# A change to a kernel

A Trainium2 kernel in raw Bass. Each change is traced through the code before it is run; then its result is given, and at the end why.

## The inputs

From the reference program:

~~~python
kernel_name = 'mk_lm_tower_d2_tok_ids4096_r4_d88e54'
~~~

The reference program's inputs, by name, type and shape:

~~~text
x: int32 [2, 1024]
L0_tok_W: float32 [1024, 4100]
L0_tok_b: float32 [1024]
L0_attn_w_down: float32 [128, 1024]
L0_attn_b_down: float32 [128]
L0_attn_w_up: float32 [1024, 128]
L0_attn_b_up: float32 [1024]
L0_attn_gate1: float32 []
L0_attn_hy_in_w: float32 [552, 128]
L0_attn_hy_conv_w: float32 [288, 1, 7]
L0_attn_hy_conv_b: float32 [288]
L0_attn_hy_dt_bias: float32 [4]
L0_attn_hy_A_log: float32 [4]
L0_attn_hy_D: float32 [4]
L0_attn_hy_fcD_w: float32 [4, 256]
L0_attn_hy_norm_w: float32 [256]
L0_attn_hy_out_w: float32 [128, 256]
L0_ffn_base_W: float32 [1024, 1024]
L0_ffn_router_W: float32 [8, 1024]
L0_ffn_lora_A: float32 [8, 1024, 16]
L0_ffn_lora_B: float32 [8, 16, 1024]
L1_attn_W_in: float32 [4096, 1024]
L1_attn_conv_w: float32 [2048, 4]
L1_attn_conv_b: float32 [2048]
L1_attn_Wx: float32 [96, 2048]
L1_attn_dt_ln_w: float32 [64]
L1_attn_b_ln_w: float32 [16]
L1_attn_c_ln_w: float32 [16]
L1_attn_Wdt: float32 [2048, 64]
L1_attn_dt_bias: float32 [2048]
L1_attn_A: float32 [2048, 16]
L1_attn_D_param: float32 [2048]
L1_attn_W_out: float32 [1024, 2048]
L1_ffn_ternary: int8 [1024, 1024]
L1_ffn_scales: float32 [8192]
~~~

## The kernel

This version passes the check below. Parts that the changes do not touch are left out, as marked.

~~~python
import concourse.bass as bass
from concourse import mybir
from contextlib import ExitStack
P = 128
FP = mybir.dt.float32
I32 = mybir.dt.int32
U32 = mybir.dt.uint32
ALU = mybir.AluOpType
ACT = mybir.ActivationFunctionType
HID = 1024
TOK = 2048
ROW = 1024
KT = HID // P
BANK = 512
LN_EPS = 1e-5
ORDER = 4
VOC1 = HID + 1
DIN = 256
DST = 16
TAP_NOW, TAP_BEFORE = 6, 5
EXPERTS, RANK = 8, 16
ER = EXPERTS * RANK
LORA_SCALE = 2.0
CHUNKS = 4
HALF = 256
LN_EXP = "natural_log_exp_and_others"
C_ROW0 = 32
class Steps:
    def __init__(self, engine, sem):
        self.engine, self.sem, self.at, self.reg = engine, sem, 0, None
    def value(self):
        return self.at if self.reg is None else self.reg + self.at
    def link(self, instruction):
        self.mark(instruction)
        self.wait()
    def mark(self, instruction):
        instruction.then_inc(self.sem, 1)
        self.at += 1
    def wait(self):
        self.engine.wait_ge(self.sem, self.value())
def apart(engine, sem):
    engine.sem_inc(sem, 1)
def identity(nc, pool, tile, sem):
    nc.gpsimd.memset(tile, 0.0).then_inc(sem, 1)
    pool.wait_ge(sem, 1)
    nc.gpsimd.affine_select(out=tile, in_=tile, compare_op=ALU.not_equal, fill=1.0, base=0,
                            pattern=[[-1, P]], channel_multiplier=1).then_inc(sem, 1)
def layer0(nc, a, h_dram):
    with ExitStack() as ctx:
        def sb(name, shape, dt=FP):
            return ctx.enter_context(nc.sbuf_tensor(name, shape, dt))
        def sem(name):
            return ctx.enter_context(nc.semaphore(name))
# ... lines 54 to 79 left out
        H = sb("l0_H", [P, 2, 4, HID])
        X = sb("l0_X", [P, 2, HID])
# ... lines 82 to 95 left out
        BC = Bs
        sp = sb("l0_sp", [P, 2, BANK])
# ... lines 98 to 110 left out
        ps = ctx.enter_context(nc.psum_tensor("l0_ps", [P, 8, BANK], FP))
# ... lines 112 to 153 left out
        s_up = sem("l0_up")
# ... lines 155 to 166 left out
        def group(q, last):
            return q // 2, q % 2, (4 + q) % 8 if q < 4 or last else (5, 0)[q % 2]
        def rows(c, tt):
            return h_dram[bass.ds(c * HALF + ((tt // 2) * ROW + (tt % 2) * P), P), :]
# ... lines 171 to 211 left out
            def gather(c, tt):
                pool.wait_ge(s_emb_free, c * 4 + (tt + 1))
                nc.gpsimd.tensor_copy(idx_now[:, tt, :], idx[:, c * 2 + 8 * (tt // 2) + tt % 2, :]).then_inc(s_now, 1)
                pool.wait_ge(s_now, c * 4 + (tt + 1))
                for k in range(ORDER):
                    nc.gpsimd.indirect_dma_start(
                        out=emb[:, tt % 2, k, :], out_offset=None, in_=a["tok_W"],
                        in_offset=bass.IndirectOffsetOnAxis(ap=idx_now[:, tt, k:k + 1], axis=0))\
                        .then_inc(s_emb[tt % 2], 16)
            def up_base(c, tt):
                h = H[:, c % 2, tt, :]
                if c == 0 and tt == 0:
                    pool.wait_ge(s_w, 16 * 11)
                pool.wait_ge(s_x, c * 8 + (tt + 1))
                nc.gpsimd.tensor_tensor(h, h, X[:, tt % 2, :], ALU.add).then_inc(s_hx, 1)
                pool.wait_ge(s_hx, c * 4 + (tt + 1))
                nc.gpsimd.tensor_tensor(h, h, up_b[:], ALU.add).then_inc(s_hb, 1)
# ... lines 229 to 241 left out
            def transposes(tt, base):
                pe.wait_ge(s_x, base + tt + 1)
                for h in range(2):
                    for q in range(4):
                        k = 4 * h + q
                        ins = nc.tensor.transpose(ps[:, 2 * tt + h, P * q:P * q + P],
                                                  X[:, tt % 2, P * k:P * k + P], ident[:])
                    ins.then_inc(s_xt, 1)
            def product(out, parts):
                for n, (lhsT, rhs) in enumerate(parts):
                    ins = nc.tensor.matmul(out, lhsT, rhs, start=(n == 0), stop=(n == len(parts) - 1))
                return ins
            def mixture(q, last=False):
                tt, h, bank = group(q, last)
                product(ps[:, bank, :], [(xTb[:, k, P * tt:P * tt + P], w_base[:, k, BANK * h:BANK * h + BANK])
                                         for k in range(KT)]
                        + [(midT[:, tt, :], w_lora_b[:, BANK * h:BANK * h + BANK])]).then_inc(s_base, 1)
# ... lines 259 to 343 left out
            def inverse_std(tt, base):
                act.wait_ge(s_var, base + tt + 1)
                step.link(nc.scalar.activation(lnv[:, tt:tt + 1], mv[:, tt, 1:2], ACT.Ln, bias=eps[:]))
                nc.scalar.activation(rstd[:, tt:tt + 1], lnv[:, tt:tt + 1], ACT.Exp, scale=-0.5).then_inc(s_rstd, 1)
            def transposed(tt, base, xT):
                for h in range(2):
                    act.wait_ge(s_xt, base + (2 * tt + h + 1))
                    nc.scalar.activation(xT[:, 4 * h:4 * h + 4, P * tt:P * tt + P],
                                         ps[:, 2 * tt + h, :].rearrange("p (k t) -> p k t", t=P), ACT.Copy)\
                        .then_inc(s_xT, 1)
            def embedded(c):
                inverse_std(0, c * 8)
                for tt in range(1, 4):
                    inverse_std(tt, c * 8)
                    transposed(tt - 1, c * 16, xTa)
                transposed(3, c * 16, xTa)
# ... lines 360 to 423 left out
            def mean_var(tt, src):
                for h in range(2):
                    ins = nc.vector.bn_stats(stats[:, tt, h, :], src[:, tt, BANK * h:BANK * h + BANK])
                step.link(ins)
                apart(dve, s_apart_dve)
                nc.vector.bn_aggr(mv[:, tt, :], stats[:, tt, :, :]).then_inc(s_var, 1)
            def normalise(tt, base, src):
                if base + tt >= 2:
                    dve.wait_ge(s_xt, 2 * (base + tt - 1))
                dve.wait_ge(s_rstd, base + tt + 1)
                ts_(X[:, tt % 2, :], src[:, tt, :], mv[:, tt, 0:1], rstd[:, tt:tt + 1], ALU.subtract, ALU.mult)\
                    .then_inc(s_x, 1)
# ... lines 436 to 448 left out
            def mixed(c, q):
                tt, h, bank = group(q, c == CHUNKS - 1)
                half = H[:, c % 2, tt, BANK * h:BANK * h + BANK]
                dve.wait_ge(s_base, c * 8 + q + 1)
                tt_(half, ps[:, bank, :], half, ALU.add).then_inc(s_h2, 1)
# ... lines 454 to 540 left out
FR = mybir.dt.float32r
DI = 2048
DT = DI // P
NS = 16
DT_RANK = 64
B_ROW, C_ROW, SSM = 64, 96, 112
TAPS = 4
RMS_EPS = 1e-6
UNITS = TOK // BANK
COLS = TAPS + 3 + NS
CONV_B, DT_B, D_P, A_0 = TAPS, TAPS + 1, TAPS + 2, TAPS + 3
HB, DL, YB, UB, GB = 0, 4, 5, 6, 7
SX = 6
OUT_ORDER = (2, 3, 0, 1)
OVER_H = 24
REP = 5
FOLDED = (0, 2, 4)
CONV_AT = (0, 2, 5, 6)
DELTA_AT = (3, 4)
PROJECT_AT = (0, 4, 8, 10, 12, 14, 16, 16, 16)
ORDER_Y = (1, 0, 3, 2, 5, 4, 6, 7)
def layer1(nc, a, h_dram, y_dram, out):
    with ExitStack() as ctx:
        def sb(name, shape, dt=FP):
            return ctx.enter_context(nc.sbuf_tensor(name, shape, dt))
        def sem(name):
            return ctx.enter_context(nc.semaphore("l1_" + name))
# ... lines 568 to 577 left out
        halo = sb("l1_halo", [P, DT, TAPS - 1])
# ... lines 579 to 585 left out
        s3 = sb("l1_s3", [P, 4, BANK])
        spl = sb("l1_spl", [P, BANK])
        up = sb("l1_up", [P, TAPS - 1 + BANK])
        acc = sb("l1_acc", [P, 2, BANK])
        stats = sb("l1_stats", [P, 8, 2, 6])
        mv = sb("l1_mv", [P, 8, 2])
        lnv = sb("l1_lnv", [P, 8])
        rstd = sb("l1_rstd", [P, 8])
        ps = ctx.enter_context(nc.psum_tensor("l1_ps", [P, 8, BANK], FP))
        slab_at = -(-nc.sbuf_base // 32) * 32
        slab = sb("l1_slab", [P, 20 * HID + 16])
        def at(name, offset, shape, dt=FP, base=slab_at):
            return nc.alloc_sbuf_tensor_at("l1_" + name, shape, dt, offset=base + offset)
        KB = 1024
        rep = at("rep", 0, [P, 2 * NS, BANK])
        dBu = at("dBu", 64 * KB, [P, 2, 4, BANK])
        H = at("H", 48 * KB, [P, 4, HID])
# ... lines 603 to 605 left out
        wh = at("wh", 0, [P, 2, HID], FR)
        wl = at("wl", 8 * KB, [P, 2, HID], FR)
# ... lines 608 to 620 left out
        delta, du = s3[:, 0:2, :], s3[:, 2:4, :]
        def column(j, n):
            return cols[:, bass.ds(j, 1), n:n + 1].rearrange("p a n -> p (a n)")
        def tile(t, j):
            return t[:, bass.ds(j, 1), :].rearrange("p a n -> p (a n)")
        def slice3(t, j):
            return t[bass.ds(j, 1), :, :].rearrange("a p n -> p (a n)")
        s_const = sem("const")
        s_w = sem("weights")
# ... lines 630 to 644 left out
        s_up = sem("up_in")
        s_edge = sem("edge")
        s_conv = sem("conv")
        s_u = sem("u_s")
        s_sg = sem("sg_s")
# ... lines 650 to 662 left out
        s_spl = sem("spl_s")
        s_delta = sem("delta")
# ... lines 665 to 670 left out
        s_sum = sem("sum")
        s_yt = sem("yt")
        s_y = sem("y")
        s_ys = sem("ys")
        s_fin = [sem(f"fin{n}") for n in range(2)]
        s_hi = sem("hi")
        s_lo = sem("lo")
        s_po = sem("po")
# ... lines 679 to 689 left out
        def rows(dram, K, t):
            return dram[K * BANK + t * P:K * BANK + (t + 1) * P, :]
        def norms_before(K):
            return 4 * (min(K + 2, UNITS) + K)
        def tiles(engine, body, first, last):
            for j in range(first):
                body(j, j % 2, j, False)
            with engine.Fori(0, (last - first) // 2) as jj:
                for par in range(2):
                    body(jj * 2 + (first + par), (first + par) % 2, first, False)
            for j in range(last, DT):
                body(j, j % 2, first, j == DT - 1)
        @block.sync
        def _(sp):
            for dst, name in ((cols, "cols"), (ln_w, "ln_w")):
                sp.dma_start(dst[:], a[name]).then_inc(s_w, 16)
            def norm_loads(K, before, tiles_=range(4)):
                for t in tiles_:
                    if t >= 2:
                        sp.wait_ge(s_xt, 2 * (before + t - 1))
                    sp.dma_start(Hn[:, t % 2, :], rows(h_dram, K, t)).then_inc(s_hn[t % 2], 16)
            def w_u(K, i):
                sp.dma_start(ring[:, 0, :], slice3(a["w_in"], i)).then_inc(s_winu, 16)
            def w_g(K, i):
                sp.dma_start(ring[:, 1, :], slice3(a["w_in"], i + DT)).then_inc(s_wing, 16)
# ... lines 715 to 725 left out
            for K in range(UNITS):
# ... lines 727 to 734 left out
                def tile_transfers(j, par, early, last, K=K, more=more):
                    m = K * DT + j
                    if early >= 1:
                        sp.wait_ge(s_y, m)
                        sp.dma_start(slice3(y_dram, m - 1), tile(u, j - 1)).then_inc(s_ys, 16)
                    if last is not True and not (isinstance(j, int) and j >= DT - 2):
                        sp.wait_ge(s_dl, m + 2)
                        sp.dma_start(w_dt[:], slice3(a["w_dt"], j + 2)).then_inc(s_wdt, 16)
                    if more and early >= 1:
                        sp.wait_ge(s_pu, m + DT)
                        w_u(K + 1, j)
                        sp.wait_ge(s_pg, m + DT)
                        w_g(K + 1, j)
                tiles(sp, tile_transfers, 4, 14)
                sp.wait_ge(s_y, K * DT + DT)
                sp.dma_start(slice3(y_dram, K * DT + DT - 1), tile(u, DT - 1)).then_inc(s_ys, 16)
                for j in range(DT):
                    sp.wait_ge(s_ys, 16 * (K * DT + j + 1))
                    if j >= 2:
                        sp.wait_ge(s_lo, K * DT + j - 1)
                    sp.dma_start(yr[:, j % 2, :], y_dram[K * DT + j, :, :]).then_inc(s_fin[j % 2], 16)
                    sp.dma_start(wr[:, j % 4, :], a["w_out"][j, :, :]).then_inc(s_fin[j % 2], 16)
                    if j % 4 == 1:
                        t = j // 4
                        sp.dma_start(H[:, t, :], rows(h_dram, K, t)).then_inc(s_hl, 16)
                def tern_loads(k, K=K):
                    if k >= 2:
                        sp.wait_ge(s_wf, K * KT + k - 1)
                    sp.dma_start(tern[:, k % 2, :].bitcast(I32), a["tern"][k, :, :]).then_inc(s_tern[k % 2], 16)
                    sp.dma_start(srow[:, k % 2, :], a["scales"][k, :].partition_broadcast(P)).then_inc(s_tern[k % 2], 16)
# ... lines 765 to 795 left out
                def gated(j, K=K):
                    pool.wait_ge(s_yt, K * DT + j + 2)
                    nc.gpsimd.tensor_tensor(tile(u, j), tile(u, j), tile(sg, j), ALU.mult).then_inc(s_y, 1)
                def fold(j, n, K=K):
                    p = FOLDED[n]
                    pool.wait_ge(s_g, (K * DT + j) * 8 + (p + 3))
                    nc.gpsimd.tensor_tensor(g[:, p % 4, 0, :], g[:, p % 4, 0, :], g[:, p % 4, 1, :], ALU.add)\
                        .then_inc(s_gs, 1)
# ... lines 804 to 822 left out
        def _(pe):
            pe.sem_inc(s_sum, 8)
            pe.wait_ge(s_const, 11)
            def transposes(t, src, x_done):
                pe.wait_ge(s_x, x_done)
                for h in range(2):
                    for q in range(4):
                        k = 4 * h + q
                        ins = nc.tensor.transpose(ps[:, 2 * t + h, P * q:P * q + P],
                                                  src[:, t % 2, P * k:P * k + P], ident[:])
                    ins.then_inc(s_xt, 1)
            def product(out_, parts):
                for n, (lhsT, rhs) in enumerate(parts):
                    ins = nc.tensor.matmul(out_, lhsT, rhs, start=(n == 0), stop=(n == len(parts) - 1))
                return ins
            def project_step(K, i, s):
                m = K * DT + i
                slot, bank, k = (0, UB, s) if s < KT else (1, GB, s - KT)
                if s == 0:
                    pe.wait_ge(s_winu, m * 16 + 16)
                    pe.wait_ge(s_up, m + 1)
                if s == KT:
                    pe.wait_ge(s_wing, m * 16 + 16)
                    pe.wait_ge(s_sg, m + 1)
                ins = nc.tensor.matmul(ps[:, bank, :], ring[:, slot, P * k:P * k + P], xT[:, k, :],
                                       start=(k == 0), stop=(k == KT - 1))
                if k == KT - 1:
                    ins.then_inc((s_pu, s_pg)[slot], 1)
            def dt_product(K, j):
                m = K * DT + j
                pe.wait_ge(s_wdt, m * 16 + 16)
                if not (K == 0 and isinstance(j, int) and j == 0):
                    pe.wait_ge(s_delta, m)
                product(ps[:, DL, :], [(w_dt[:], ssm[0:DT_RANK, :])]).then_inc(s_dl, 1)
# ... lines 857 to 869 left out
            def dt_b_c(K):
                w = w_x if K else w_x0
                pe.wait_ge(s_wx, K * 16 + 16)
                pe.wait_ge(s_u, K * DT + DT + 1)
                product(ps[0:SSM, SX, :], [(w[:, j, :], u[:, j, :]) for j in range(DT)]).then_inc(s_ssm, 1)
            def mean_squares(K):
                pe.wait_ge(s_sqr, K + 1)
                product(ps[0:SSM, SX + 1, :], [(block1[:], sqr[:])]).then_inc(s_ms, 1)
            dt_b_c(0)
            mean_squares(0)
            for K in range(UNITS):
# ... lines 881 to 893 left out
                def y_sums(j, par, early, last, K=K, more=more):
                    m = K * DT + j
                    for at_, p in enumerate(ORDER_Y):
# ... lines 897 to 903 left out
                        if p in FOLDED:
                            pe.wait_ge(s_gs, m * len(FOLDED) + (FOLDED.index(p) + 1))
                        else:
                            pe.wait_ge(s_g, m * 8 + (p + 3))
# ... lines 908 to 912 left out
                if more:
                    for s in range(2 * KT):
                        project_step(K + 1, DT - 1, s)
                pe.wait_ge(s_yt, K * DT + DT + 1)
                if more:
                    pe.wait_ge(s_up, (K + 2) * DT + 1)
                    pe.wait_ge(s_sg, (K + 2) * DT + 1)
                def split_products(parts, w, first, last):
                    for t in range(4):
                        xh_, xl_ = parts(t)
                        for n, (l, r) in enumerate(((xh_, 0), (xh_, 1), (xl_, 0))):
                            for h in range(2):
                                ins = nc.tensor.matmul(ps[:, 2 * t + h, :], l, w[r][:, BANK * h:BANK * h + BANK],
                                                       start=(first and n == 0), stop=(last and n == 2))
                    return ins
                for j in range(DT):
                    pe.wait_ge(s_lo, K * DT + j + 1)
                    split_products(lambda t: (yh[:, j % 2, P * t:P * t + P], yl[:, j % 2, P * t:P * t + P]),
                                   (wh[:, j % 2, :], wl[:, j % 2, :]), j == 0, j == DT - 1).then_inc(s_po, 1)
                if more:
                    pe.wait_ge(s_h3, K * 4 + 1)
                    dt_b_c(K + 1)
# ... lines 935 to 959 left out
        def _(act):
# ... lines 961 to 967 left out
            def inverse_std(t, done):
                act.wait_ge(s_var, done)
                step.link(nc.scalar.activation(lnv[:, t:t + 1], mv[:, t, 1:2], ACT.Ln, bias=eps5[:]))
                nc.scalar.activation(rstd[:, t:t + 1], lnv[:, t:t + 1], ACT.Exp, scale=-0.5).then_inc(s_rstd, 1)
            def transposed(t, dst, done):
                for h in range(2):
                    act.wait_ge(s_xt, done + 2 * t + h + 1)
                    nc.scalar.activation(dst[:, 4 * h:4 * h + 4, P * t:P * t + P],
                                         ps[:, 2 * t + h, :].rearrange("p (k t) -> p k t", t=P), ACT.Copy)\
                        .then_inc(s_xT, 1)
            def softplus(K, j, part):
                if part == 0:
                    act.wait_ge(s_dl, K * DT + j + 1)
                    step.link(nc.scalar.activation(spl[:], ps[:, DL, :], ACT.Abs, bias=column(j, DT_B)))
                elif part == 1:
                    step.link(nc.scalar.activation(spl[:], spl[:], ACT.Exp, scale=-1.0))
                else:
                    nc.scalar.activation(spl[:], spl[:], ACT.Ln, bias=1.0).then_inc(s_spl, 1)
            def take_u(K, i):
                m = K * DT + i
                act.wait_ge(s_pu, m + 1)
                act.wait_ge(s_edge, m + 1)
                nc.scalar.activation(up[:, TAPS - 1:], ps[:, UB, :], ACT.Copy).then_inc(s_up, 1)
            def silu_gate(K, i):
                m = K * DT + i
                act.wait_ge(s_pg, m + 1)
                if K:
                    act.wait_ge(s_y, m - DT + 1)
                nc.scalar.activation(tile(sg, i), ps[:, GB, :], ACT.Silu).then_inc(s_sg, 1)
            def silu_u(K, i):
                m = K * DT + i
                act.wait_ge(s_conv, m + 1)
                if K:
                    act.wait_ge(s_ys, (m - DT + 1) * 16)
                nc.scalar.activation(tile(u, i), acc[:, 0, :], ACT.Silu, bias=column(i, CONV_B)).then_inc(s_u, 1)
            nc.scalar.preload_act_table_set(LN_EXP)
            for t in range(4):
                inverse_std(t, t + 1)
                transposed(t, xh, 0)
            def high_weights(i, slot):
                act.wait_ge((s_winu, s_wing)[slot], 16 * i + 16)
                nc.scalar.activation(wh[:, slot, :], ring[:, slot, :], ACT.Copy).then_inc(s_wh[slot], 1)
            def project_0(i, more):
                take_u(0, i)
                if more:
                    high_weights(i + 1, 0)
                silu_gate(0, i)
                if more:
                    high_weights(i + 1, 1)
                silu_u(0, i)
            high_weights(0, 0)
            high_weights(0, 1)
            nc.scalar.preload_act_table(ACT.Silu)
            with act.Fori(0, DT - 1) as i:
                project_0(i, True)
            project_0(DT - 1, False)
            nc.scalar.preload_act_table_set(LN_EXP)
            for t in range(4):
                inverse_std(t, 4 + t + 1)
                transposed(t, xT, 8)
            def inverse_rms(K):
                act.wait_ge(s_ssm, K + 1)
                nc.scalar.activation(sqr[:], ps[0:SSM, SX, :], ACT.Square).then_inc(s_sqr, 1)
                act.wait_ge(s_ms, K + 1)
                step.link(nc.scalar.activation(rr[:], ps[0:SSM, SX + 1, :], ACT.Ln, scale=rlen[:], bias=eps6[0:SSM, :]))
                nc.scalar.activation(rr[:], rr[:], ACT.Exp, scale=-0.5).then_inc(s_rr, 1)
            inverse_rms(0)
            for K in range(UNITS):
                more = K + 1 < UNITS
                act.wait_ge(s_ssmn, K + 1)
                if K:
                    act.wait_ge(s_fl, K * KT)
                nc.scalar.activation(sh[:], ssm[:], ACT.Copy).then_inc(s_sh, 1)
                for part in range(3):
                    softplus(K, 0, part)
                for n in range(0, 2 * NS, 2):
                    act.wait_ge(s_bp, K * 2 * NS + n + 1)
                    if K and n == OVER_H:
                        act.wait_ge(s_out, K * 64)
                    nc.scalar.activation(rep[:, n, :], ps[:, REP + n % 3, :], ACT.Copy).then_inc(s_repa, 1)
                def decays(j, par, early, last, K=K, more=more):
                    m = K * DT + j
                    act.wait_ge(s_delta, m + 1)
                    for n in range(NS):
                        if n % 2 == 0:
                            act.wait_ge(s_g, m * 8 + (n // 2 + 1))
                        nc.scalar.activation(ps[:, HB + n % 4, :], delta[:, par, :], ACT.Exp, scale=column(j, A_0 + n))\
                            .then_inc(s_dA, 1)
                        if n == 3 and more and early >= 2:
                            if early >= 3:
                                silu_u(K + 1, j - 3)
                            silu_gate(K + 1, j - 2)
                            nc.scalar.preload_act_table_set(LN_EXP)
                        if 4 <= n < 7 and not last:
                            softplus(K, j + 1, n - 4)
                        if n == 13 and more and early >= 1:
                            take_u(K + 1, j - 1)
                for j in range(4):
                    decays(j, j % 2, j, False)
                at_, pairs = step.at, 5
                with act.Fori(0, pairs) as jj:
                    step.reg = jj * 4
                    for par in range(2):
                        decays(jj * 2 + (4 + par), par, 4, False)
                assert step.at == at_ + 4
                step.reg, step.at = None, at_ + 4 * pairs
                decays(DT - 2, 0, 4, False)
                decays(DT - 1, 1, 4, True)
                def high(j, K=K):
                    act.wait_ge(s_fin[j % 2], K * 256 + (j // 2) * 32 + 32)
                    if j >= 2:
                        act.wait_ge(s_po, K * DT + j - 1)
                    elif K:
                        act.wait_ge(s_pf, K * KT)
                    nc.scalar.activation(yh[:, j % 2, :], yr[:, j % 2, :], ACT.Copy)
                    nc.scalar.activation(wh[:, j % 2, :], wr[:, j % 4, :], ACT.Copy).then_inc(s_hi, 1)
                if more:
                    silu_u(K + 1, DT - 3)
                    silu_gate(K + 1, DT - 2)
                    take_u(K + 1, DT - 1)
                    silu_u(K + 1, DT - 2)
                high(0)
                high(1)
                if more:
                    silu_gate(K + 1, DT - 1)
                    silu_u(K + 1, DT - 1)
                nc.scalar.preload_act_table_set(LN_EXP)
                for j in range(2, DT):
                    high(j)
# ... lines 1097 to 1120 left out
        def _(dve):
# ... lines 1122 to 1128 left out
            def mean_var(t, src):
                for h in range(2):
                    ins = nc.vector.bn_stats(stats[:, t, h, :], src[:, BANK * h:BANK * h + BANK])
                step.link(ins)
                nc.vector.bn_aggr(mv[:, t, :], stats[:, t, :, :]).then_inc(s_var, 1)
            def project_norm(K, v0, tiles_=range(4)):
                for t in tiles_:
                    dve.wait_ge(s_hn[t % 2], K * 32 + (t // 2) * 16 + 16)
                    mean_var(t, Hn[:, t % 2, :])
                    dve.wait_ge(s_rstd, v0 + t + 1)
                    ts_(Hn[:, t % 2, :], Hn[:, t % 2, :], mv[:, t, 0:1], rstd[:, t:t + 1], ALU.subtract, ALU.mult)\
                        .then_inc(s_x, 1)
            def normalise_dt_b_c(K):
                dve.wait_ge(s_sqr, K + 1)
                ts_(raw[:], ps[0:SSM, SX, :], ln_w[:], None, ALU.mult).then_inc(s_raw, 1)
                dve.wait_ge(s_raw, K + 1)
                dve.wait_ge(s_rr, K + 1)
                tt_(ssm[:], raw[:], rr[:], ALU.mult).then_inc(s_ssmn, 1)
            def edge(K, i):
                if K % 2:
                    nc.vector.tensor_copy(up[:, 0:TAPS - 1], tile(halo, i)).then_inc(s_edge, 1)
                else:
                    nc.vector.memset(up[:, 0:TAPS - 1], 0.0).then_inc(s_edge, 1)
            def conv(K, i, part, last=False):
                m = K * DT + i
                if part == 0:
                    dve.wait_ge(s_up, m + 2)
                    dve.wait_ge(s_edge, m + 1)
                    step.mark(ts_(acc[:, 1, :], up[:, 0:BANK], column(i, 0), None, ALU.mult))
                elif part < TAPS - 1:
                    step.wait()
                    step.mark(stt(acc[:, 1, :], up[:, part:part + BANK], column(i, part), acc[:, 1, :], ALU.mult, ALU.add))
                else:
                    if K % 2 == 0:
                        nc.vector.tensor_copy(tile(halo, i), up[:, BANK:BANK + TAPS - 1])
                    step.wait()
                    dve.wait_ge(s_u, m + 1)
                    stt(acc[:, 0, :], up[:, 3:3 + BANK], column(i, 3), acc[:, 1, :], ALU.mult, ALU.add).then_inc(s_conv, 1)
                    if not last:
                        edge(K, i + 1)
            def make_delta(K, j, par, part):
                m = K * DT + j
                if part == 0:
                    dve.wait_ge(s_spl, m + 1)
                    step.mark(ts_(delta[:, par, :], ps[:, DL, :], column(j, DT_B), 0.0, ALU.add, ALU.max))
                else:
                    step.wait()
                    tt_(delta[:, par, :], delta[:, par, :], spl[:], ALU.add).then_inc(s_delta, 1)
            def finish_y(K, j):
                m = K * DT + j
                dve.wait_ge(s_sum, m * 8 + 16)
                stt(tile(u, j), tile(u, j), column(j, D_P), ps[:, YB, :], ALU.mult, ALU.add).then_inc(s_yt, 1)
            def low(dst, src, high, sem_):
                tt_(dst, src, high.bitcast(FP), ALU.subtract).then_inc(sem_, 1)
            def low_ssm(K):
                dve.wait_ge(s_sh, K + 1)
                low(sl[:], ssm[:], sh[:], s_sl)
            def low_tiles(x0, ts=range(4)):
                for t in ts:
                    for h in range(2):
                        dve.wait_ge(s_xT, x0 + 2 * t + h + 1)
                        part = lambda x: x[:, 4 * h:4 * h + 4, P * t:P * t + P]
                        low(part(xl), ps[:, 2 * t + h, :].rearrange("p (k t) -> p k t", t=P), part(xh), s_xl)
            def low_weights(i, slot):
                dve.wait_ge(s_wh[slot], i + 1)
                low(wl[:, slot, :], ring[:, slot, :], wh[:, slot, :], s_wl[slot])
            project_norm(0, 0)
            low_weights(0, 0)
            low_weights(0, 1)
            low_tiles(0)
            edge(0, 0)
            at_, per = step.at, TAPS - 1
            with dve.Fori(0, DT - 1) as i:
                step.reg = i * per
                low_weights(i + 1, 0)
                for part in range(TAPS):
                    conv(0, i, part)
                low_weights(i + 1, 1)
            step.reg, step.at = None, at_ + per * (DT - 1)
            for part in range(TAPS):
                conv(0, DT - 1, part, last=True)
            project_norm(1, 4)
            normalise_dt_b_c(0)
            for K in range(UNITS):
                more = K + 1 < UNITS
                hf = K % 2
                if K == 0:
                    low_ssm(0)
                make_delta(K, 0, 0, 0)
                make_delta(K, 0, 0, 1)
                for n in range(1, 2 * NS, 2):
                    dve.wait_ge(s_bp, K * 2 * NS + n + 1)
                    if K and n == OVER_H + 1:
                        dve.wait_ge(s_out, K * 64)
                    nc.vector.tensor_copy(rep[:, n, :], ps[:, REP + n % 3, :]).then_inc(s_repd, 1)
                dve.wait_ge(s_repa, K * NS + NS)
                if more:
                    edge(K + 1, 0)
                def scan_tile(j, par, early, last, K=K, more=more, hf=hf):
                    m = K * DT + j
                    def scan(n):
                        dve.wait_ge(s_dA, m * NS + (n + 1))
                        if n % 4 == 0:
                            dve.wait_ge(s_dBu, m * 4 + (n // 4 + 1))
                        init = state[:, bass.ds(j, 1), n:n + 1].rearrange("p a n -> p (a n)") if hf else 0.0
                        nc.vector.tensor_tensor_scan(ps[:, HB + n % 4, :], ps[:, HB + n % 4, :],
                                                     dBu[:, (n // 4) % 2, n % 4, :], init, ALU.mult, ALU.add)\
                            .then_inc(s_scan, 1)
                    for p in range(8):
                        scan(2 * p)
                        scan(2 * p + 1)
                        if p == 1 and early >= 1:
                            finish_y(K, j - 1)
                        if p in CONV_AT and more and early >= 2:
                            conv(K + 1, j - 2, CONV_AT.index(p))
                        if p in DELTA_AT and not last:
                            make_delta(K, j + 1, 1 - par, DELTA_AT.index(p))
                        dve.wait_ge(s_sum, m * 8 + (ORDER_Y.index((p + 4) % 8) + 1 + (8 if p >= 4 else 0)))
                        dve.wait_ge(s_scan, m * NS + (2 * p + 2 + 8))
                        h2 = ps[:, HB + 2 * (p % 2):HB + 2 * (p % 2) + 2, :]
                        if hf == 0:
                            nc.vector.tensor_copy(state[:, bass.ds(j, 1), 2 * p:2 * p + 2],
                                                  h2[:, :, BANK - 1:BANK].rearrange("p n a -> p a n"))
                        tt_(g[:, p % 4, :, :], h2, rep[:, NS + 2 * p:NS + 2 * p + 2, :], ALU.mult).then_inc(s_g, 1)
                for j in range(4):
                    scan_tile(j, j % 2, j, False)
                at_, pairs = step.at, 5
                per = 2 * (1 + (TAPS - 1 if more else 0))
                with dve.Fori(0, pairs) as jj:
                    step.reg = jj * per
                    for par in range(2):
# ... lines 1260 to 1263 left out
                scan_tile(DT - 1, 1, 4, True)
                finish_y(K, DT - 1)
                if more:
                    for i in (DT - 2, DT - 1):
                        for part in range(TAPS):
                            conv(K + 1, i, part, last=(i == DT - 1))
                for j in range(DT):
                    if j >= 2:
                        dve.wait_ge(s_po, K * DT + j - 1)
                    dve.wait_ge(s_hi, K * DT + j + 1)
                    tt_(yl[:, j % 2, :], yr[:, j % 2, :], yh[:, j % 2, :].bitcast(FP), ALU.subtract)
                    low(wl[:, j % 2, :], wr[:, j % 4, :], wh[:, j % 2, :], s_lo)
                dve.wait_ge(s_po, K * DT + DT)
                dve.wait_ge(s_hl, K * 64 + 64)
                for t in (3, 0, 1, 2):
# ... lines 1279 to 1315 left out
def layouts(x, L0_tok_W, L0_tok_b, L0_attn_w_down, L0_attn_b_down, L0_attn_w_up, L0_attn_b_up, L0_attn_gate1,
# ... lines 1317 to 1320 left out
    P, DIN, DST, HD = 128, 256, 16, 64
    def k_tiles(w_t):
        return w_t.reshape(-1, P, w_t.shape[1]).transpose(1, 0, 2)
    def channels(v):
        return v.reshape((-1, P) + v.shape[1:]).swapaxes(0, 1)
# ... lines 1326 to 1339 left out
    def apart(v):
        return np.concatenate([v[:DST], np.zeros_like(v[:DST]), v[DST:]])
# ... lines 1342 to 1350 left out
    conv = np.concatenate([L0_attn_hy_conv_w[:, 0, :], L0_attn_hy_conv_b[:, None]], axis=1)
# ... lines 1352 to 1354 left out
def layouts1(L1_attn_W_in, L1_attn_conv_w, L1_attn_conv_b, L1_attn_Wx, L1_attn_dt_ln_w, L1_attn_b_ln_w,
# ... lines 1356 to 1358 left out
    P, DI, NS, RANK = 128, 2048, 16, 64
    f = L1_attn_W_in.dtype
    def channels(v):
        return v.reshape(-1, P, v.shape[1]).swapaxes(0, 1)
    def rows_padded(w):
        return np.concatenate([w[:RANK + NS], np.zeros((NS,) + w.shape[1:], f), w[RANK + NS:]], axis=0)
# ... lines 1365 to 1375 left out
def tower(nc, a, out):
    h_dram = nc.dram_tensor("residual", (TOK, HID), FP).ap()
    layer0(nc, a, h_dram)
    y_dram = nc.dram_tensor("gated_y", (UNITS * DT, P, BANK), FP).ap()
    layer1(nc, a, h_dram, y_dram, out)
def kernel(**inputs):
# ... lines 1382 to 1387 left out
    a = {name: nc.dram_tensor(f"in_{name}", v.shape, mybir.dt.from_np(v.dtype), kind="ExternalInput").ap()
         for name, v in arrays.items()}
    out = nc.dram_tensor("out", (TOK, HID), FP, kind="ExternalOutput").ap()
# ... lines 1391 to 1394 left out
~~~

## The check

Each version is built for the chip and then run in the instruction-level simulator with its race detector on. The run must end, and the outputs must be finite and agree with the reference within bounds. A version can fail by a data race, a semaphore race, a deadlock, NaN or inf, wrong values, a read of memory that it has not written, or a refusal by the build. The simulator fills memory that was never written with NaN and refuses most reads of bytes that still belong to an earlier tile.

## Change 1, to the kernel above

~~~diff
--- before.py
+++ after.py
@@ -555,9 +555,9 @@
 OVER_H = 24
 REP = 5
 FOLDED = (0, 2, 4)
-CONV_AT = (0, 2, 5, 6)
-DELTA_AT = (3, 4)
-PROJECT_AT = (0, 4, 8, 10, 12, 14, 16, 16, 16)
+CONV_AT = (4, 5, 6)
+DELTA_AT = 3
+PROJECT_AT = (0, 8, 8, 10, 12, 14, 16, 16, 16)
 ORDER_Y = (1, 0, 3, 2, 5, 4, 6, 7)
 def layer1(nc, a, h_dram, y_dram, out):
     with ExitStack() as ctx:
@@ -586,7 +586,6 @@
         s3 = sb("l1_s3", [P, 4, BANK])
         spl = sb("l1_spl", [P, BANK])
         up = sb("l1_up", [P, TAPS - 1 + BANK])
-        acc = sb("l1_acc", [P, 2, BANK])
         stats = sb("l1_stats", [P, 8, 2, 6])
         mv = sb("l1_mv", [P, 8, 2])
         lnv = sb("l1_lnv", [P, 8])
@@ -623,6 +622,8 @@
             return cols[:, bass.ds(j, 1), n:n + 1].rearrange("p a n -> p (a n)")
         def tile(t, j):
             return t[:, bass.ds(j, 1), :].rearrange("p a n -> p (a n)")
+        def acc_bank(K):
+            return UB if K else YB
         def slice3(t, j):
             return t[bass.ds(j, 1), :, :].rearrange("a p n -> p (a n)")
         s_const = sem("const")
@@ -671,7 +672,7 @@
         s_sum = sem("sum")
         s_yt = sem("yt")
         s_y = sem("y")
-        s_ys = sem("ys")
+        s_ys = [sem(f"ys{n}") for n in range(2)]
         s_fin = [sem(f"fin{n}") for n in range(2)]
         s_hi = sem("hi")
         s_lo = sem("lo")
@@ -736,7 +737,7 @@
                     m = K * DT + j
                     if early >= 1:
                         sp.wait_ge(s_y, m)
-                        sp.dma_start(slice3(y_dram, m - 1), tile(u, j - 1)).then_inc(s_ys, 16)
+                        sp.dma_start(slice3(y_dram, m - 1), tile(u, j - 1)).then_inc(s_ys[1 - par], 16)
                     if last is not True and not (isinstance(j, int) and j >= DT - 2):
                         sp.wait_ge(s_dl, m + 2)
                         sp.dma_start(w_dt[:], slice3(a["w_dt"], j + 2)).then_inc(s_wdt, 16)
@@ -747,9 +748,9 @@
                         w_g(K + 1, j)
                 tiles(sp, tile_transfers, 4, 14)
                 sp.wait_ge(s_y, K * DT + DT)
-                sp.dma_start(slice3(y_dram, K * DT + DT - 1), tile(u, DT - 1)).then_inc(s_ys, 16)
+                sp.dma_start(slice3(y_dram, K * DT + DT - 1), tile(u, DT - 1)).then_inc(s_ys[1], 16)
                 for j in range(DT):
-                    sp.wait_ge(s_ys, 16 * (K * DT + j + 1))
+                    sp.wait_ge(s_ys[j % 2], 16 * (K * (DT // 2) + j // 2 + 1))
                     if j >= 2:
                         sp.wait_ge(s_lo, K * DT + j - 1)
                     sp.dma_start(yr[:, j % 2, :], y_dram[K * DT + j, :, :]).then_inc(s_fin[j % 2], 16)
@@ -840,7 +841,7 @@
                 slot, bank, k = (0, UB, s) if s < KT else (1, GB, s - KT)
                 if s == 0:
                     pe.wait_ge(s_winu, m * 16 + 16)
-                    pe.wait_ge(s_up, m + 1)
+                    pe.wait_ge(s_u, m + 1)
                 if s == KT:
                     pe.wait_ge(s_wing, m * 16 + 16)
                     pe.wait_ge(s_sg, m + 1)
@@ -913,22 +914,27 @@
                 if more:
                     for s in range(2 * KT):
                         project_step(K + 1, DT - 1, s)
-                pe.wait_ge(s_yt, K * DT + DT + 1)
-                if more:
-                    pe.wait_ge(s_up, (K + 2) * DT + 1)
-                    pe.wait_ge(s_sg, (K + 2) * DT + 1)
-                def split_products(parts, w, first, last):
+                def split_products(parts, w, first, last, free=None):
                     for t in range(4):
+                        if free:
+                            free(t)
                         xh_, xl_ = parts(t)
                         for n, (l, r) in enumerate(((xh_, 0), (xh_, 1), (xl_, 0))):
                             for h in range(2):
                                 ins = nc.tensor.matmul(ps[:, 2 * t + h, :], l, w[r][:, BANK * h:BANK * h + BANK],
                                                        start=(first and n == 0), stop=(last and n == 2))
                     return ins
+                def scan_banks_free(t, K=K, more=more):
+                    if t == YB // 2:
+                        pe.wait_ge(s_yt, K * DT + DT + 1)
+                    if t == UB // 2 and more:
+                        pe.wait_ge(s_u, (K + 2) * DT + 1)
+                        pe.wait_ge(s_sg, (K + 2) * DT + 1)
                 for j in range(DT):
                     pe.wait_ge(s_lo, K * DT + j + 1)
                     split_products(lambda t: (yh[:, j % 2, P * t:P * t + P], yl[:, j % 2, P * t:P * t + P]),
-                                   (wh[:, j % 2, :], wl[:, j % 2, :]), j == 0, j == DT - 1).then_inc(s_po, 1)
+                                   (wh[:, j % 2, :], wl[:, j % 2, :]), j == 0, j == DT - 1,
+                                   scan_banks_free if j == 0 else None).then_inc(s_po, 1)
                 if more:
                     pe.wait_ge(s_h3, K * 4 + 1)
                     dt_b_c(K + 1)
@@ -975,31 +981,40 @@
                     nc.scalar.activation(dst[:, 4 * h:4 * h + 4, P * t:P * t + P],
                                          ps[:, 2 * t + h, :].rearrange("p (k t) -> p k t", t=P), ACT.Copy)\
                         .then_inc(s_xT, 1)
-            def softplus(K, j, part):
+            def softplus(K, j, par, part):
                 if part == 0:
                     act.wait_ge(s_dl, K * DT + j + 1)
+                    step.mark(nc.scalar.activation(delta[:, par, :], ps[:, DL, :], ACT.Relu, bias=column(j, DT_B)))
+                elif part == 1:
                     step.link(nc.scalar.activation(spl[:], ps[:, DL, :], ACT.Abs, bias=column(j, DT_B)))
-                elif part == 1:
+                elif part == 2:
                     step.link(nc.scalar.activation(spl[:], spl[:], ACT.Exp, scale=-1.0))
                 else:
-                    nc.scalar.activation(spl[:], spl[:], ACT.Ln, bias=1.0).then_inc(s_spl, 1)
+                    nc.scalar.activation(ps[:, DL, :], spl[:], ACT.Ln, bias=1.0).then_inc(s_spl, 1)
             def take_u(K, i):
                 m = K * DT + i
                 act.wait_ge(s_pu, m + 1)
-                act.wait_ge(s_edge, m + 1)
-                nc.scalar.activation(up[:, TAPS - 1:], ps[:, UB, :], ACT.Copy).then_inc(s_up, 1)
+                act.wait_ge(s_conv, m)
+                act.wait_ge(s_u, m + 1)
+                step.mark(nc.scalar.activation(up[:, TAPS - 1:], ps[:, UB, :], ACT.Copy))
+                if K % 2:
+                    step.link(nc.scalar.activation(up[:, 0:TAPS - 1], tile(halo, i), ACT.Copy))
+                else:
+                    step.link(nc.scalar.activation(tile(halo, i), ps[:, UB, BANK - TAPS + 1:BANK], ACT.Copy))
+                nc.scalar.activation(ps[:, acc_bank(K), :], ps[:, UB, :], ACT.Copy, scale=column(i, TAPS - 1))\
+                    .then_inc(s_up, 1)
             def silu_gate(K, i):
                 m = K * DT + i
                 act.wait_ge(s_pg, m + 1)
                 if K:
                     act.wait_ge(s_y, m - DT + 1)
                 nc.scalar.activation(tile(sg, i), ps[:, GB, :], ACT.Silu).then_inc(s_sg, 1)
-            def silu_u(K, i):
+            def silu_u(K, i, par=0, half=0):
                 m = K * DT + i
                 act.wait_ge(s_conv, m + 1)
                 if K:
-                    act.wait_ge(s_ys, (m - DT + 1) * 16)
-                nc.scalar.activation(tile(u, i), acc[:, 0, :], ACT.Silu, bias=column(i, CONV_B)).then_inc(s_u, 1)
+                    act.wait_ge(s_ys[par], ((K - 1) * (DT // 2) + half + 1) * 16)
+                nc.scalar.activation(tile(u, i), ps[:, acc_bank(K), :], ACT.Silu, bias=column(i, CONV_B)).then_inc(s_u, 1)
             nc.scalar.preload_act_table_set(LN_EXP)
             for t in range(4):
                 inverse_std(t, t + 1)
@@ -1018,8 +1033,11 @@
             high_weights(0, 0)
             high_weights(0, 1)
             nc.scalar.preload_act_table(ACT.Silu)
+            at_, per = step.at, 2
             with act.Fori(0, DT - 1) as i:
+                step.reg = i * per
                 project_0(i, True)
+            step.reg, step.at = None, at_ + per * (DT - 1)
             project_0(DT - 1, False)
             nc.scalar.preload_act_table_set(LN_EXP)
             for t in range(4):
@@ -1038,14 +1056,14 @@
                 if K:
                     act.wait_ge(s_fl, K * KT)
                 nc.scalar.activation(sh[:], ssm[:], ACT.Copy).then_inc(s_sh, 1)
-                for part in range(3):
-                    softplus(K, 0, part)
+                for part in range(4):
+                    softplus(K, 0, 0, part)
                 for n in range(0, 2 * NS, 2):
                     act.wait_ge(s_bp, K * 2 * NS + n + 1)
                     if K and n == OVER_H:
                         act.wait_ge(s_out, K * 64)
                     nc.scalar.activation(rep[:, n, :], ps[:, REP + n % 3, :], ACT.Copy).then_inc(s_repa, 1)
-                def decays(j, par, early, last, K=K, more=more):
+                def decays(j, par, half, early, last, K=K, more=more):
                     m = K * DT + j
                     act.wait_ge(s_delta, m + 1)
                     for n in range(NS):
@@ -1054,25 +1072,25 @@
                         nc.scalar.activation(ps[:, HB + n % 4, :], delta[:, par, :], ACT.Exp, scale=column(j, A_0 + n))\
                             .then_inc(s_dA, 1)
                         if n == 3 and more and early >= 2:
-                            if early >= 3:
-                                silu_u(K + 1, j - 3)
+                            silu_u(K + 1, j - 2, par, half - 1)
                             silu_gate(K + 1, j - 2)
                             nc.scalar.preload_act_table_set(LN_EXP)
-                        if 4 <= n < 7 and not last:
-                            softplus(K, j + 1, n - 4)
-                        if n == 13 and more and early >= 1:
+                        if 3 <= n < 7 and not last:
+                            softplus(K, j + 1, 1 - par, n - 3)
+                        if n == 8 and more and early >= 1:
                             take_u(K + 1, j - 1)
                 for j in range(4):
-                    decays(j, j % 2, j, False)
+                    decays(j, j % 2, j // 2, j, False)
                 at_, pairs = step.at, 5
+                per = 2 * (3 + (2 if more else 0))
                 with act.Fori(0, pairs) as jj:
-                    step.reg = jj * 4
+                    step.reg = jj * per
                     for par in range(2):
-                        decays(jj * 2 + (4 + par), par, 4, False)
-                assert step.at == at_ + 4
-                step.reg, step.at = None, at_ + 4 * pairs
-                decays(DT - 2, 0, 4, False)
-                decays(DT - 1, 1, 4, True)
+                        decays(jj * 2 + (4 + par), par, jj + 2, 4, False)
+                assert step.at == at_ + per
+                step.reg, step.at = None, at_ + per * pairs
+                decays(DT - 2, 0, DT // 2 - 1, 4, False)
+                decays(DT - 1, 1, DT // 2 - 1, 4, True)
                 def high(j, K=K):
                     act.wait_ge(s_fin[j % 2], K * 256 + (j // 2) * 32 + 32)
                     if j >= 2:
@@ -1082,15 +1100,14 @@
                     nc.scalar.activation(yh[:, j % 2, :], yr[:, j % 2, :], ACT.Copy)
                     nc.scalar.activation(wh[:, j % 2, :], wr[:, j % 4, :], ACT.Copy).then_inc(s_hi, 1)
                 if more:
-                    silu_u(K + 1, DT - 3)
+                    silu_u(K + 1, DT - 2, 0, DT // 2 - 1)
                     silu_gate(K + 1, DT - 2)
                     take_u(K + 1, DT - 1)
-                    silu_u(K + 1, DT - 2)
                 high(0)
                 high(1)
                 if more:
                     silu_gate(K + 1, DT - 1)
-                    silu_u(K + 1, DT - 1)
+                    silu_u(K + 1, DT - 1, 1, DT // 2 - 1)
                 nc.scalar.preload_act_table_set(LN_EXP)
                 for j in range(2, DT):
                     high(j)
@@ -1144,36 +1161,24 @@
                 dve.wait_ge(s_raw, K + 1)
                 dve.wait_ge(s_rr, K + 1)
                 tt_(ssm[:], raw[:], rr[:], ALU.mult).then_inc(s_ssmn, 1)
-            def edge(K, i):
-                if K % 2:
-                    nc.vector.tensor_copy(up[:, 0:TAPS - 1], tile(halo, i)).then_inc(s_edge, 1)
-                else:
-                    nc.vector.memset(up[:, 0:TAPS - 1], 0.0).then_inc(s_edge, 1)
-            def conv(K, i, part, last=False):
+            def no_past(K):
+                nc.vector.memset(up[:, 0:TAPS - 1], 0.0).then_inc(s_edge, 1)
+                dve.wait_ge(s_edge, K // 2 + 1)
+            def conv(K, i, part):
                 m = K * DT + i
+                acc = ps[:, acc_bank(K), :]
                 if part == 0:
                     dve.wait_ge(s_up, m + 2)
-                    dve.wait_ge(s_edge, m + 1)
-                    step.mark(ts_(acc[:, 1, :], up[:, 0:BANK], column(i, 0), None, ALU.mult))
-                elif part < TAPS - 1:
-                    step.wait()
-                    step.mark(stt(acc[:, 1, :], up[:, part:part + BANK], column(i, part), acc[:, 1, :], ALU.mult, ALU.add))
-                else:
-                    if K % 2 == 0:
-                        nc.vector.tensor_copy(tile(halo, i), up[:, BANK:BANK + TAPS - 1])
-                    step.wait()
-                    dve.wait_ge(s_u, m + 1)
-                    stt(acc[:, 0, :], up[:, 3:3 + BANK], column(i, 3), acc[:, 1, :], ALU.mult, ALU.add).then_inc(s_conv, 1)
-                    if not last:
-                        edge(K, i + 1)
-            def make_delta(K, j, par, part):
-                m = K * DT + j
-                if part == 0:
-                    dve.wait_ge(s_spl, m + 1)
-                    step.mark(ts_(delta[:, par, :], ps[:, DL, :], column(j, DT_B), 0.0, ALU.add, ALU.max))
                 else:
                     step.wait()
-                    tt_(delta[:, par, :], delta[:, par, :], spl[:], ALU.add).then_inc(s_delta, 1)
+                tap = stt(acc, up[:, part:part + BANK], column(i, part), acc, ALU.mult, ALU.add)
+                if part < TAPS - 2:
+                    step.mark(tap)
+                else:
+                    tap.then_inc(s_conv, 1)
+            def make_delta(K, j, par):
+                dve.wait_ge(s_spl, K * DT + j + 1)
+                tt_(delta[:, par, :], ps[:, DL, :], delta[:, par, :], ALU.add).then_inc(s_delta, 1)
             def finish_y(K, j):
                 m = K * DT + j
                 dve.wait_ge(s_sum, m * 8 + 16)
@@ -1196,17 +1201,17 @@
             low_weights(0, 0)
             low_weights(0, 1)
             low_tiles(0)
-            edge(0, 0)
-            at_, per = step.at, TAPS - 1
+            no_past(0)
+            at_, per = step.at, TAPS - 2
             with dve.Fori(0, DT - 1) as i:
                 step.reg = i * per
                 low_weights(i + 1, 0)
-                for part in range(TAPS):
+                for part in range(TAPS - 1):
                     conv(0, i, part)
                 low_weights(i + 1, 1)
             step.reg, step.at = None, at_ + per * (DT - 1)
-            for part in range(TAPS):
-                conv(0, DT - 1, part, last=True)
+            for part in range(TAPS - 1):
+                conv(0, DT - 1, part)
             project_norm(1, 4)
             normalise_dt_b_c(0)
             for K in range(UNITS):
@@ -1214,16 +1219,15 @@
                 hf = K % 2
                 if K == 0:
                     low_ssm(0)
-                make_delta(K, 0, 0, 0)
-                make_delta(K, 0, 0, 1)
+                make_delta(K, 0, 0)
                 for n in range(1, 2 * NS, 2):
                     dve.wait_ge(s_bp, K * 2 * NS + n + 1)
                     if K and n == OVER_H + 1:
                         dve.wait_ge(s_out, K * 64)
                     nc.vector.tensor_copy(rep[:, n, :], ps[:, REP + n % 3, :]).then_inc(s_repd, 1)
                 dve.wait_ge(s_repa, K * NS + NS)
-                if more:
-                    edge(K + 1, 0)
+                if more and K % 2:
+                    no_past(K + 1)
                 def scan_tile(j, par, early, last, K=K, more=more, hf=hf):
                     m = K * DT + j
                     def scan(n):
@@ -1239,10 +1243,10 @@
                         scan(2 * p + 1)
                         if p == 1 and early >= 1:
                             finish_y(K, j - 1)
-                        if p in CONV_AT and more and early >= 2:
-                            conv(K + 1, j - 2, CONV_AT.index(p))
-                        if p in DELTA_AT and not last:
-                            make_delta(K, j + 1, 1 - par, DELTA_AT.index(p))
+                        if p in CONV_AT and more and early >= 1:
+                            conv(K + 1, j - 1, CONV_AT.index(p))
+                        if p == DELTA_AT and not last:
+                            make_delta(K, j + 1, 1 - par)
                         dve.wait_ge(s_sum, m * 8 + (ORDER_Y.index((p + 4) % 8) + 1 + (8 if p >= 4 else 0)))
                         dve.wait_ge(s_scan, m * NS + (2 * p + 2 + 8))
                         h2 = ps[:, HB + 2 * (p % 2):HB + 2 * (p % 2) + 2, :]
@@ -1253,7 +1257,7 @@
                 for j in range(4):
                     scan_tile(j, j % 2, j, False)
                 at_, pairs = step.at, 5
-                per = 2 * (1 + (TAPS - 1 if more else 0))
+                per = 2 * (TAPS - 2) if more else 0
                 with dve.Fori(0, pairs) as jj:
                     step.reg = jj * per
                     for par in range(2):
@@ -1264,9 +1268,8 @@
                 scan_tile(DT - 1, 1, 4, True)
                 finish_y(K, DT - 1)
                 if more:
-                    for i in (DT - 2, DT - 1):
-                        for part in range(TAPS):
-                            conv(K + 1, i, part, last=(i == DT - 1))
+                    for part in range(TAPS - 1):
+                        conv(K + 1, DT - 1, part)
                 for j in range(DT):
                     if j >= 2:
                         dve.wait_ge(s_po, K * DT + j - 1)
~~~

### Trace

1. The diff, hunk by hunk.
   - Constants: `CONV_AT` (4,5,6), `DELTA_AT` 3, and `PROJECT_AT` puts all eight u-steps at place 0.
   - SBUF `acc` goes. `acc_bank` gives bank 5 (`YB`) for unit 0 and bank 6 (`UB`) later.
   - `s_ys` becomes two semaphores by tile parity, in the stores and the reloads.
   - PE: `project_step` waits on `s_u`, and `split_products` gets `free(t)`.
   - ACT: `softplus` has four parts, with Relu into `delta` and Ln into bank 4. `take_u` copies `up` and `halo` and seeds the accumulator. `silu_u` reads PSUM one tile earlier.
   - DVE: `edge` becomes `no_past`, `conv` has three taps, and `make_delta` is one add.
   - Step counts in the loops change.

2. Arithmetic. `take_u` writes `scale=column(i, TAPS - 1)` times u, which is tap 3. `conv` adds taps 0, 1, 2 from `up[:, part:part+BANK]`. All four taps are present, and the bias stays in `silu_u`. Softplus is relu(x+b) + ln(1+exp(-|x+b|)), as before.

3. Engine step counts.
   - ACT unit 0: `mark` + `link` = 2 per trip, `per = 2`, and 15 trips add 30.
   - ACT `decays`: Relu, Abs, Exp make 3 and `take_u` makes 2, so two tiles give 10 = `2 * (3 + 2)`; 6 in the last unit.
   - DVE `conv`: parts 0 and 1 mark, part 2 raises `s_conv`, so 2 per tile; two tiles give 4 = `2 * (TAPS - 2)`. Without `more` it is 0 and no step wait runs.
   The counts agree.

4. `up[:, 0:3]`: who writes it? Unit 0: `no_past(0)` waits `s_edge` 1. Unit 1: ACT copies `halo(i)`, filled in unit 0 from `ps[:, UB, 509:512]`. Unit 2: `no_past(2)` is called when K=1 and waits `s_edge` 2. Unit 3 copies `halo` again. Even units never write these columns from ACT, so zeros last all 16 tiles. Overwriting `up` while DVE still reads it is barred by `act.wait_ge(s_conv, m)`: at m=16 it needs conv(0,15). The memset for unit 2 follows conv(1,15) on DVE.

5. Bank 6 in place. The `up` copy and the halo instruction finish before the scaled copy, because `link` waits for both marks. `conv` part 0 waits `s_up` m+2 (the counter's seed of one agrees with the old wait). Later parts wait on `step`, and `silu_u` waits `s_conv` m+1. Could PE start the next u product early? `pe.wait_ge(s_u, m + 1)` counts a seed plus m silus, as does `dt_b_c`'s `K * DT + DT + 1`, so silu m-1 has read the bank. Each `stt` has one PSUM input, `acc`, and writes fp32, which is legal.

6. Bank 5 in unit 0. The first transposes use all banks, and `low_tiles(0)` reads bank 5. The first u product needs all low parts, so `s_pu` 1 should follow those reads; its waits are left out. At the far end PE transposes unit 1's tiles into bank 5 for t=2. Is silu_u(0,15) finished? The transpose waits `s_x`, DVE's normalise waits `s_rstd`, and ACT raises that after `silu_u`. The Trainium skill's PSUM page gives ACT a strict FIFO, and `high` likewise lets `s_hi` on `wh` cover the earlier `yh` write. Ordered.

7. Bank 4 and `delta`. Relu and Abs read bank 4, and Ln writes it after both complete. DVE waits `s_spl` before its add. The next `dt_product` waits `s_delta`, so PE does not overlap. Relu for tile j+1 overwrites tile j-1's `delta` at n=3. At n=2 ACT waited `s_g` m*8+2; with the seed of two implied by `p + 3`, that is g(7) of tile j-1. That g follows every scan, decay and dBu of j-1, and dBu is fed by du. The old reader is done.

8. Deadlock in steady state, tile j=6, unit 0 preparing unit 1.
   - ACT n=3 issues its exp, then silu_u(1,4), needing conv(1,4), done in DVE tile 5 at p=6, and store 4.
   - SP issued store 4 at the head of `tile_transfers(5)`, after `s_y`; `silu_gate(1,4)` needed that same `s_y` here before.
   - PE's u product for (1,5) then has `s_u`. Its place-0 g is p=1, needing only dA 0..3.
   - ACT n=8 takes u; its `s_g` wait is p=2. The n=8 exp precedes `take_u` and the n=9 exp follows it, so DVE reaches `conv` at p=4 after both.
   - `softplus` starts at n=3 rather than n=4, but behind the exp n=3, so g(0) and g(1) can still finish, just as before.
   No cycle appears in the printed lines; part of `y_sums` is left out.

9. First and last tiles. At j=1, `take_u(K+1,0)` needs `s_conv` 16(K+1), already met. After the loop ACT runs silu_u(14), gate(14), take_u(15), high(0), high(1), gate(15), silu_u(15). DVE's conv(15) precedes its first `s_lo`, and the first two `high` calls need no `s_po` of this unit. PE blocked at t=3 on `s_u` is therefore released.

10. `s_ys` counts. The store of j-1 goes to `s_ys[1 - par]`. For silu_u(1,4): par 0, half 2, threshold (0+2+1)*16=48, after stores 0, 2, 4. In the Fori, j=4+2jj+par gives j-2 half jj+1 = `half - 1`. Can store 6 fill the count for store 4? y(6) needs ACT tile 6 to pass the very wait for store 4, so no. The last unit's stores are on one SP queue and the reload counts equal 16*(24+j//2+1); the parity split narrows what can share a count.

11. `free(t)`. t=0,1 write banks 0-3: PE has waited for every g of tile 15 and for `s_lo`, which DVE raises later. t=2 waits `s_yt` before banks 4 and 5. t=3 waits `s_u` and `s_sg` before banks 6 and 7.

12. Overwriting `u` one tile earlier: finish_y, gating and the store have all read u(j-2) once `s_ys` arrives. The tables also hold: the ScalarE page says cheap functions such as relu and copy sit in every set, and LN_EXP is reloaded before Exp and Ln. A per-partition scale on Copy is not barred by that page, which allows pointer scales.

13. Weighing: no fault was found. The riskiest access is the in-place accumulation in bank 6 between PE, ACT and DVE, closed by `pe.wait_ge(s_u, m + 1)`. Residual doubt lies in left-out lines and in other uses of `s3`. The forecast is a pass.

Verdict before the run: it passes the check (chance of passing: 77 in 100).

### Result

The version passed the check.

## Why change 1 passed

A near version failed with a semaphore race:

~~~text
SemaphoreRace: SP (I-3441) increments semaphore 206:l1_ys from 16 to 32 and is not ordered after Activation (I-9771)'s wait for it >= 16, which can be met by SP (I-3433) (incremented it to 16) and also by this update: on hardware the wait may pass after either.
~~~

From that version to this one (the hunks that bear on the fault; 5 others are left out):

~~~diff
--- before.py
+++ after.py
@@ -673,5 +673,5 @@
         s_yt = sem("yt")
         s_y = sem("y")
-        s_ys = sem("ys")
+        s_ys = [sem(f"ys{n}") for n in range(2)]
         s_fin = [sem(f"fin{n}") for n in range(2)]
         s_hi = sem("hi")
@@ -738,5 +738,5 @@
                     if early >= 1:
                         sp.wait_ge(s_y, m)
-                        sp.dma_start(slice3(y_dram, m - 1), tile(u, j - 1)).then_inc(s_ys, 16)
+                        sp.dma_start(slice3(y_dram, m - 1), tile(u, j - 1)).then_inc(s_ys[1 - par], 16)
                     if last is not True and not (isinstance(j, int) and j >= DT - 2):
                         sp.wait_ge(s_dl, m + 2)
@@ -749,7 +749,7 @@
                 tiles(sp, tile_transfers, 4, 14)
                 sp.wait_ge(s_y, K * DT + DT)
-                sp.dma_start(slice3(y_dram, K * DT + DT - 1), tile(u, DT - 1)).then_inc(s_ys, 16)
+                sp.dma_start(slice3(y_dram, K * DT + DT - 1), tile(u, DT - 1)).then_inc(s_ys[1], 16)
                 for j in range(DT):
-                    sp.wait_ge(s_ys, 16 * (K * DT + j + 1))
+                    sp.wait_ge(s_ys[j % 2], 16 * (K * (DT // 2) + j // 2 + 1))
                     if j >= 2:
                         sp.wait_ge(s_lo, K * DT + j - 1)
@@ -1010,9 +1010,9 @@
                     act.wait_ge(s_y, m - DT + 1)
                 nc.scalar.activation(tile(sg, i), ps[:, GB, :], ACT.Silu).then_inc(s_sg, 1)
-            def silu_u(K, i):
+            def silu_u(K, i, par=0, half=0):
                 m = K * DT + i
                 act.wait_ge(s_conv, m + 1)
                 if K:
-                    act.wait_ge(s_ys, (m - DT + 1) * 16)
+                    act.wait_ge(s_ys[par], ((K - 1) * (DT // 2) + half + 1) * 16)
                 nc.scalar.activation(tile(u, i), ps[:, acc_bank(K), :], ACT.Silu, bias=column(i, CONV_B)).then_inc(s_u, 1)
             nc.scalar.preload_act_table_set(LN_EXP)
@@ -1073,5 +1073,5 @@
                             .then_inc(s_dA, 1)
                         if n == 3 and more and early >= 2:
-                            silu_u(K + 1, j - 2)
+                            silu_u(K + 1, j - 2, par, half - 1)
                             silu_gate(K + 1, j - 2)
                             nc.scalar.preload_act_table_set(LN_EXP)
~~~

The riskiest point is the earlier `silu_u(K + 1, j - 2, par, half - 1)`: it overwrites `u` of tile j-2, so the store of that tile must have landed.

In the near version every store raised one `s_ys`. At j=2 Activation waits for `(m - DT + 1) * 16` = 16, store 0. Store 1 is released by `s_y`, which follows `finish_y(K, 1)` at p=1 of tile 2. That needs only decays 0 to 3, all issued before the wait. Nothing puts store 1's increment after the wait or after store 0's increment, and the message names the first: 16 to 32, not ordered after the wait for 16. That the ids are stores 0 and 1 is likely, from the values.

Now `.then_inc(s_ys[1 - par], 16)` sends store 1 to the other semaphore. The next increment on `s_ys[0]` is store 2, issued after `finish_y(K, 2)` in tile 3, whose scans need decays behind the wait.

The rule comes from the message. The Trainium skill's DMA page gives the hardware reason: two DMAs in flight that share a semaphore can fill its count together. The earlier kernel waited a tile later, on `silu_u(K + 1, j - 3)`. Why one semaphore passed there the printed lines do not show: store 1 could be issued before that later wait too.

The trace in hindsight. The forecast was right. Step 10 decided it: threshold 48 for silu_u(1,4) recounts as (0+2+1)*16, and store 6 does wait on decays behind that wait.

One argument is unsupported: "The last unit's stores are on one SP queue". The DMA page says completion is not FIFO per issuing engine, so for the reloads the queue does not order the stores' increments. The checker accepted them; on a chip this is not run.

Steps 6, 8 and 11 lean partly on left-out lines, as does step 7 for the readers of `s3`. The pass settles, for the simulator, the doubts about in-place accumulation, deadlock and other uses of `s3`.

To carry over. When a change moves a wait on a DMA count earlier, check whether the next DMA on that semaphore can be issued before the wait passes; if so, and if its increment is not ordered after the increments that the wait counts either, check that a split by buffer puts its increment elsewhere and orders the next one on the same semaphore behind the wait or behind the increments it counts.
